# A change to a kernel

A Trainium2 kernel in raw Bass. Each change is traced through the code before it is run; then its result is given, and at the end why.

## The inputs

From the reference program:

~~~python
kernel_name = 'mk_hybrid_d2_jaxref_r8_12bae8'
~~~

The reference program's inputs, by name, type and shape:

~~~text
L0_attn_a_x: float32 [2, 512, 512]
L0_attn_a_w_q: float32 [512, 512]
L0_attn_a_w_k: float32 [512, 512]
L0_attn_a_w_v: float32 [512, 512]
L0_attn_a_w_o: float32 [512, 512]
L0_attn_b_W_in: float32 [2048, 512]
L0_attn_b_conv_w: float32 [1024, 4]
L0_attn_b_conv_b: float32 [1024]
L0_attn_b_W_x: float32 [64, 1024]
L0_attn_b_W_dt: float32 [1024, 32]
L0_attn_b_b_dt: float32 [1024]
L0_attn_b_A_log: float32 [1024, 16]
L0_attn_b_D: float32 [1024]
L0_attn_b_W_out: float32 [512, 1024]
L0_ffn_w_gate: float32 [1376, 512]
L0_ffn_b_gate: float32 [1376]
L0_ffn_w_up: float32 [1376, 512]
L0_ffn_b_up: float32 [1376]
L0_ffn_w_down: float32 [512, 1376]
L0_ffn_b_down: float32 [512]
L1_attn_a_wq: float32 [4096, 512]
L1_attn_a_wk: float32 [1024, 512]
L1_attn_a_wv: float32 [1024, 512]
L1_attn_a_wo: float32 [512, 4096]
L1_attn_b_w_gate: float32 [1376, 512]
L1_attn_b_w_up: float32 [1376, 512]
L1_attn_b_w_down: float32 [512, 1376]
L1_ffn_route_w: float32 [8, 512]
L1_ffn_A: float32 [8, 16, 512]
L1_ffn_Bw: float32 [8, 512, 16]
~~~

## The kernel

This version passes the check below. Parts that the changes do not touch are left out, as marked.

~~~python
from contextlib import ExitStack
import numpy as np
import concourse.bass as bass
from concourse import mybir
F32 = mybir.dt.float32
F32R = mybir.dt.float32r
I32 = mybir.dt.int32
BF16 = mybir.dt.bfloat16
ALU = mybir.AluOpType
ACT = mybir.ActivationFunctionType
AX = mybir.AxisListType
P = 128
B, L, H = 2, 512, 512
TT, HC = L // P, H // P
INTER = 1376
FK = -(-INTER // P)
D_IN, N_ST, R_DT, K_CONV = 1024, 16, 32, 4
DT = D_IN // P
A_HEADS, A_DK = 32, 16
G_KV, G_REP, G_HD = 8, 4, 128
GH = G_KV * G_REP
SYS, IMG = 35, 107
E, R_LORA = 8, 16
EW = E * R_LORA + E
A_QUADS = A_HEADS // 4
A_ROWS = 3 * A_DK
A_LAG = 6
A_VW = 32
BITS = 5
ARENA = 19300
TOPK = INTER // 2
TK_W = [512, 512, INTER - 1024]
LN_EPS, RMS_EPS = 1e-5, 1e-6
RING, RING_IN = 8, 4
HL = L // 2
QS = 8
NG = 4
SEG = HL + 1
G_RING = 3
def unit_names():
    names = [("aq", m) for m in range(HC)] + [("ak", m) for m in range(HC)]
    names += [("av", c) for c in range(HC)] + [("ao", c) for c in range(HC)]
    names += [(w, k) for k in range(FK) for w in ("fg", "fu", "fd")]
    names += [(w, i) for i in range(DT) for w in ("mx", "mg", "mo")]
    names += [("gv", i) for i in range(2 * HC)] + [("gk", g) for g in range(G_KV)]
    names += [(w, h) for h in range(G_KV * G_REP) for w in ("gq", "go")]
    names += [(w, j, c) for j in range(len(TK_W)) for w in ("tg", "tu") for c in range(HC)]
    names += [("td", k) for k in range(FK)]
    return names
UNIT_AT = {n: i for i, n in enumerate(unit_names())}
def schedule():
    s = []
    def ffn(b):
        s = []
        for k in range(FK + 1):
            s += [("fproj", b, k), ("fmul", b, k)] if k < FK else []
            s += [("fdown", b, k - 1)] if k else []
        return s
    def scan(b):
        return [("scan", b, half, i, q) for half in range(2) for i in range(DT) for q in range(N_ST // QS)]
    def back(b):
        return [("mback", b, i) for i in range(DT + 1)]
    def front(b):
        return [("mproj", b), ("mssm", b), ("mturn", b)]
    def mix(a, c):
        out, done = [], 0
        for n, item in enumerate(a):
            out.append(item)
            want = (n + 1) * len(c) // len(a)
            out += c[done:want]
            done = want
        return out
# ... lines 73 to 112 left out
def scan_group(b, half, i, g):
    return ((2 * b + half) * DT + i) * (N_ST // NG) + g
def columns(widths):
    at, out = 0, {}
    for name, w in widths:
        out[name] = (at, at + w)
        at += w
    return out, at
CONST, CONST_W = columns([("ident", P), ("mask", P), ("key_scale", P), ("cos", L), ("sin", L), ("rev", E)])
SMALL, SMALL_W = columns([("b_gate", FK), ("b_up", FK), ("conv_w", DT * K_CONV), ("conv_b", DT), ("b_dt", DT), ("D", DT),
                          ("A_log", DT * N_ST), ("W_x", DT * 64), ("W_dt", D_IN), ("route_A", HC * (E * R_LORA + E)), ("Bw", H)])
SEMS = """const_in small_in bdown_in x_in_0 x_in_1 x_out unit_in_0 unit_in_1 unit_in_2 unit_in_3
unit_hi unit_split unit_used consts_ready eps_set negA_exp dve_step act_step x_added
ln_stat ln_sqrt ln_rows ln_turned ln_hi ln_lo
a_proj a_hi a_lo a_stack_out_0 a_stack_out_1 a_stack_in_0 a_stack_in_1 a_stack_in_2 a_v a_v_kept a_ones a_kept_ones
a_scores a_max a_max_split a_max_turned a_max_rows a_max_in_0 a_max_in_1 a_ones_in a_scores_T a_exp a_values a_quad_kept a_quad_turned a_normed o_turned o_hi o_lo a_out
f_gate f_up f_gated f_mul f_split f_acc
m_proj m_pad_zero m_pad m_conv m_silu m_ssm m_ssm_kept m_rms_in m_rms_sqrt m_rows m_turned m_rows_kept m_bc_out m_bc_in_0 m_bc_in_1
m_dt_pre m_dt_exp m_dt_ln m_dt_clip m_dt_sub m_dtx m_dA m_u m_h m_hc m_y m_y_kept
g_v g_v_kept g_k g_q g_swap g_cos g_rot g_roped g_q_high g_k_split g_q_split g_scores g_shift g_exp g_p g_turned g_pT_act g_pT_dve
g_values g_hi g_lo g_out
l_h l_read l_wh l_turned l_kept l_out
k_bits k_cand k_count k_mask k_gate k_up k_silu k_up_kept k_abs k_masked k_turned k_hi k_lo k_acc
""".split()
def added_by_row(items):
    per = dict(attn_out=TT, gqa=TT * G_KV, lora=TT, topk=TT)
    total, done = 0, {}
    for it in items:
        n = per.get(it[0], 0)
        if it[0] == "fdown" and it[2] == FK - 1 or it[0] == "mback" and it[2] == DT:
            n = TT
        total += n
        done[it[1]] = total if n else done.get(it[1], 0)
    return done
def hybrid_layers(nc, x_d, units_d, const_d, small_d, bdown_d, out_d):
# ... lines 148 to 152 left out
    for it in items:
        first_unit.append(n)
        n += len(item_units(it))
    with ExitStack() as ctx:
        def sb(name, shape, dt=F32):
            return ctx.enter_context(nc.sbuf_tensor(name, shape, dt))
        s = {n: ctx.enter_context(nc.semaphore(n)) for n in SEMS}
# ... lines 160 to 183 left out
        f_g = sb("f_g", [P, 512])
        f_s = sb("f_s", [P, 512])
        f_hi = sb("f_hi", [P, 2, 512], F32R)
        f_lo = sb("f_lo", [P, 2, 512], F32R)
# ... lines 188 to 190 left out
        def cut(stage, words, parts=1, dt=F32):
            at = cuts.get(stage, 0)
            cuts[stage] = at + words
            base, size = areas["rows" if stage in ("n", "l", "m_rows") else "stages"]
            assert cuts[stage] <= size, (stage, cuts[stage])
            t = nc.alloc_sbuf_tensor_at(f"{stage}_{at}", [P, words * 4 // mybir.dt.size(dt)], dt, offset=base + 4 * at, align_bytes=4)
            return t[:, :] if parts == 1 else t[:, :].rearrange("p (a c) -> p a c", a=parts)
# ... lines 198 to 213 left out
        m_e, m_l, m_dt = cut("m_rows", 2 * HL, 2), cut("m_rows", 2 * HL, 2), cut("m_rows", 4 * HL, 4)
        m_v, m_dtx = cut("m", 2 * HL, 2), cut("m", 2 * HL, 2)
        m_dA, m_st = cut("m", 2 * NG * SEG, 2 * NG), cut("m", G_RING * NG * SEG, G_RING * NG)
# ... lines 217 to 249 left out
        ps = ctx.enter_context(nc.psum_tensor("ps", [P, 8, 512], F32))
        def col(name, lo=0, hi=None):
            a, b = (CONST if name in CONST else SMALL)[name]
            t = const if name in CONST else small
            return t[:, a + lo:(a + hi if hi is not None else b)]
        def across(ap, n):
            return ap.unsqueeze(ap.ndim).broadcast_to(list(ap.shape) + [n])
        ident = col("ident")
        stack_d = nc.dram_tensor("stack_scratch", (B, 2, 3, A_HEADS, A_DK, L), F32, kind="Internal").ap()
        bc_d = nc.dram_tensor("bc_scratch", (B, 2 * N_ST, L), F32, kind="Internal").ap()
        def counting(eng, step=None):
            made, seen, uses = {}, {}, {}
            def did(ins, sem=None):
                sem = step if sem is None else sem
                ins.then_inc(sem, 1)
                made[sem.name] = made.get(sem.name, 0) + 1
                eng.wait_ge(sem, made[sem.name])
            def go(ins, sem=None):
                sem = step if sem is None else sem
                ins.then_inc(sem, 1)
                made[sem.name] = made.get(sem.name, 0) + 1
            def own(sem, back):
                if made.get(sem.name, 0) > back:
                    eng.wait_ge(sem, made[sem.name] - back)
            def need(sem, k=1):
                seen[sem.name] = seen.get(sem.name, 0) + k
                eng.wait_ge(sem, seen[sem.name])
            def reuse(name, sem, depth=1, step=1):
                uses[name] = uses.get(name, 0) + 1
                if uses[name] > depth:
                    eng.wait_ge(sem, step * (uses[name] - depth))
            def f_reuse():
                uses["f"] = uses.get("f", 0) + 1
                if uses["f"] > 2:
                    eng.wait_ge(s["unit_used"], down_units[uses["f"] - 3] + 1)
            def skip_f():
                uses["f"] = uses.get("f", 0) + 1
# ... lines 287 to 294 left out
            def load_units(upto):
                while at["u"] < min(upto, len(order)):
                    u = at["u"]
                    if u >= RING_IN:
                        sp.wait_ge(s["unit_split"], u - RING_IN + 1)
                    sp.dma_start(w_in[:, u % RING_IN], units_d[UNIT_AT[order[u]]]).then_inc(unit_in[u % RING_IN], 16)
                    at["u"] += 1
            def load_bc(b, half, q):
                for r in (q * QS, q * QS + 4, N_ST + q * QS, N_ST + q * QS + 4):
                    sp.dma_start(m_bc[:, r:r + 4], bc_d[b, r:r + 4, half * HL:(half + 1) * HL].partition_broadcast(P))\
                        .then_inc(bc_in[q], 16)
# ... lines 306 to 319 left out
                                c["need"](sem)
# ... lines 321 to 327 left out
                    def load_quad(j):
                        if j > 2:
                            sp.wait_ge(s["a_scores_T"], 4 * A_HEADS * b + 16 * (j - 2))
                        for qk, dst in ((0, a_q), (1, a_k)):
                            for h in range(4):
                                row = h % 2 * 64
                                sp.dma_start(dst[row:row + A_ROWS, j % 3 * 2 + h // 2].bitcast(F32), stack_d[b, qk, :, 4 * j + h])\
                                    .then_inc(stack_in[j % 3], 16)
# ... lines 336 to 374 left out
            def split_units(upto):
                while at["u"] < min(upto, len(order)):
                    u = at["u"]
                    raw, r = w_in[:, u % RING_IN], u % RING
                    pool.wait_ge(unit_in[u % RING_IN], 16 * (u // RING_IN + 1))
                    if u >= RING:
                        pool.wait_ge(s["unit_used"], u - RING + 1)
                    c["did"](nc.gpsimd.tensor_scalar(w_hi[:, r], raw, 1.0, 1.0, ALU.mult, ALU.mult), s["unit_hi"])
                    c["did"](nc.gpsimd.tensor_tensor(w_lo[:, r], raw, w_hi[:, r].bitcast(F32), ALU.subtract), s["unit_split"])
                    at["u"] += 1
# ... lines 385 to 389 left out
                        c["did"](nc.gpsimd.tensor_tensor(k_s[:, t], k_u[:, t], k_abs[:, t], ALU.mult), s["k_masked"])
# ... lines 391 to 399 left out
                        c["did"](nc.gpsimd.tensor_tensor(sw, sw, col("sin"), ALU.mult), s["g_rot"])
# ... lines 401 to 404 left out
                            c["did"](nc.gpsimd.tensor_tensor(g_q_lo[:, r], g_qk[:, r], g_q_hi[:, r].bitcast(F32), ALU.subtract), s["g_q_split"])
# ... lines 406 to 410 left out
        def _(pe):
            c = counting(pe)
            need = c["need"]
            T = nc.tensor
            drains, drained = {}, {}
            at = {"u": 0, "owed": 0, "stacks": [0, 0, 0], "maxima": [0, 0], "ones": 0}
            def claim(bank, sem):
                if bank in drained:
                    pe.wait_ge(*drained[bank])
                drains[sem.name] = drains.get(sem.name, 0) + 1
                drained[bank] = (sem, drains[sem.name])
                return ps[:, bank]
            def mm(out, lhsT, rhs, start, stop, sem=None):
                ins = T.matmul(out, lhsT, rhs, start=start, stop=stop)
                if sem is not None:
                    ins.then_inc(sem, 1)
                elif at["owed"]:
                    ins.then_inc(s["unit_used"], at["owed"])
                    at["owed"] = 0
            def mm3(out, lhi, llo, rhi, rlo, start, stop, sem=None):
                mm(out, llo, rhi, start, False)
                mm(out, lhi, rlo, False, False)
                mm(out, lhi, rhi, False, stop, sem)
            def turn(out, in_, sem=None):
                ins = T.transpose(out, in_, ident)
                if sem is not None:
                    ins.then_inc(sem, 1)
            def unit(name, ahead=0):
                u = at["u"] + ahead
                assert order[u] == name, (order[u], name)
                pe.wait_ge(s["unit_split"], u + 1)
                return w_hi[:, u % RING], w_lo[:, u % RING]
            def release(k=1):
                at["u"] += k
                at["owed"] += k
            def project(bank_ap, name, b, sem):
                hi, lo = unit(name)
                for k in range(HC):
                    w = slice(k * P, (k + 1) * P)
                    mm3(bank_ap, hi[:, w], lo[:, w], hT_hi[:, b, k], hT_lo[:, b, k], k == 0, k == HC - 1,
                        sem if k == HC - 1 else None)
                release()
            def rows(bank_ap, names, src_hi, src_lo, t, width, sem):
                for k in range(HC):
                    hi, lo = unit(names[k], k)
                    w = slice(t * P, (t + 1) * P)
                    mm3(bank_ap[:, 0:width], src_hi[:, k, w], src_lo[:, k, w], hi[:, 0:width], lo[:, 0:width],
                        k == 0, k == HC - 1, sem if k == HC - 1 else None)
            def turn_tiles(src, turned, drain):
                for k in range(HC):
                    o = claim(k, drain)
                    for t in range(TT):
                        turn(o[:, t * P:(t + 1) * P], src[:, t, k * P:(k + 1) * P], turned if t == TT - 1 else None)
            def ln(b):
                need(s["ln_rows"], TT)
                turn_tiles(xn, s["ln_turned"], s["ln_lo"])
                need(s["ln_lo"], HC)
            def attn_qkv(b):
                for w in ("aq", "ak"):
                    for m in range(HC):
                        project(claim(4 + m % 2, s["a_lo"]), (w, m), b, s["a_proj"])
                for t in range(TT):
                    rows(claim(t, s["a_v_kept"]), [("av", k) for k in range(HC)], hT_hi[:, b], hT_lo[:, b], t, H, s["a_v"])
                release(HC)
                need(s["a_v_kept"], TT)
            def attn_heads(b):
                if b == 0:
                    need(s["a_kept_ones"], 2 * TT)
                def maxima(k):
                    j, bank = k // TT - 1, 6 + (k // TT - 1) % 2
                    if k % TT == 0 and 0 <= j < A_QUADS:
                        need(s["a_max_split"])
                        turn(claim(bank, s["a_max_rows"])[0:32, 0:P], a_max_hl[:, j % 2].bitcast(F32), s["a_max_turned"])
                for k in range(TT * A_QUADS + A_LAG + 3):
# ... lines 485 to 524 left out
                    if kQ >= 0 and kQ % TT == 0:
                        o = claim(6 + kQ // TT % 2, s["a_normed"])
                        for t in range(TT):
                            turn(o[:, t * P:(t + 1) * P], a_quad[:, t * P:(t + 1) * P], s["a_quad_turned"] if t == TT - 1 else None)
            def attn_out(b):
                need(s["a_normed"], A_HEADS // 4)
                turn_tiles(a_o, s["o_turned"], s["o_lo"])
                need(s["o_lo"], HC)
                for t in range(TT):
                    rows(claim(4 + t % 2, s["x_added"]), [("ao", k) for k in range(HC)], a_oT_hi, a_oT_lo, t, H, s["a_out"])
                release(HC)
            def down(name, k, last, split, acc, kp=P):
                need(split)
                hi, lo = unit(name)
                for t in range(TT):
                    if k == 0:
                        claim(t, s["x_added"])
                    w = slice(t * P, (t + 1) * P)
                    mm3(ps[:, t], f_hi[0:kp, k % 2, w], f_lo[0:kp, k % 2, w], hi[0:kp], lo[0:kp], k == 0, k == last,
                        acc if k == last else None)
                release()
            def fproj(b, k):
                project(claim(4, s["f_gated"]), ("fg", k), b, s["f_gate"])
                project(claim(5, s["f_mul"]), ("fu", k), b, s["f_up"])
            def fdown(b, k):
                down(("fd", k), k, FK - 1, s["f_split"], s["f_acc"])
            def mproj(b):
                for i in range(DT):
                    project(claim(4 + i % 2, s["m_pad"]), ("mx", i), b, s["m_proj"])
            def mssm(b):
                need(s["m_silu"], DT)
                claim(6, s["m_ssm_kept"])
                for t in range(TT):
                    for i in range(DT):
                        mm(ps[:, 6, t * 64:(t + 1) * 64], m_xs[:, i, t * P:(t + 1) * P], col("W_x", i * 64, (i + 1) * 64),
                           i == 0, i == DT - 1, s["m_ssm"] if (t, i) == (TT - 1, DT - 1) else None)
            def mturn(b):
                need(s["m_rows"])
                o = claim(7, s["m_rows_kept"])
                for t in range(TT):
                    turn(o[0:64, t * P:(t + 1) * P], m_ssm[:, t], s["m_turned"] if t == TT - 1 else None)
            def scan_first(b):
                need(s["m_rows_kept"])
            def scan(b, half, i, q):
                def time_steps(i):
                    o = claim(6, s["m_dt_clip"])
                    for r in range(2):
                        mm(o[:, r * HL:(r + 1) * HL], col("W_dt", (i + r) * P, (i + r + 1) * P)[0:R_DT],
                           m_ssmT[0:R_DT, half * HL:(half + 1) * HL], True, True, s["m_dt_pre"] if r else None)
                if (half, i, q) == (0, 0, 0):
                    scan_first(b)
                if (i, q) == (0, 0):
                    time_steps(0)
                if q == 0:
                    if i % 2 and i + 1 < DT:
                        time_steps(i + 1)
                    claim(7, s["m_y_kept"])
                for g in range(q * QS // NG, (q + 1) * QS // NG):
                    need(s["m_hc"])
                    slot = scan_group(b, half, i, g) % G_RING * NG
                    for r in range(NG):
                        st = g * NG + r
                        mm(ps[:, 7, 0:HL], ident, m_st[:, slot + r, 1:SEG], st == 0, st == N_ST - 1, s["m_y"] if r == NG - 1 else None)
            def mback(b, i):
                if i < DT:
                    project(claim(4 + i % 2, s["f_gated"]), ("mg", i), b, s["f_gate"])
                    drains[s["f_mul"].name] += 1
                if i:
                    down(("mo", i - 1), i - 1, DT - 1, s["f_split"], s["f_acc"])
# ... lines 594 to 598 left out
                def claim_rope(bank):
                    o = claim(bank, s["g_swap"])
                    drains["g_swap"] += 1
                    drained[bank] = (s["g_swap"], drains["g_swap"])
                    return o
# ... lines 604 to 627 left out
                def turns(h, t):
                    need(s["g_p"])
                    o = claim(4 + t % 2, s["g_pT_act"] if t else s["g_pT_dve"])
                    for kt in range(t + 1):
                        turn(o[:, kt * P:(kt + 1) * P], g_p[t][:, kt * P:(kt + 1) * P], s["g_turned"] if kt == t else None)
                def values(h):
                    need(s["g_pT_act"], TT - 1)
                    need(s["g_pT_dve"])
                    o = claim(6, s["g_lo"])
                    for kt in range(TT):
                        mm(o[:, kt * P:], g_v[:, kt, h // G_REP * P:(h // G_REP + 1) * P], g_pT[:, kt, kt * P:],
                           kt == 0, kt == TT - 1, s["g_values"] if kt == TT - 1 else None)
                def out_rows(g, tiles):
                    if 0 in tiles:
                        need(s["g_lo"], G_REP)
                    for t in tiles:
                        o = claim(g_out_bank[t], s["x_added"])
                        for r in range(G_REP):
                            hi, lo = unit(("go", g * G_REP + r), r)
                            w = slice(t * P, (t + 1) * P)
                            mm3(o, g_a_hi[:, r, w], g_a_lo[:, r, w], hi, lo, r == 0, r == G_REP - 1,
                                s["g_out"] if r == G_REP - 1 else None)
                    if TT - 1 in tiles:
                        release(G_REP)
# ... lines 652 to 701 left out
            for n, it in enumerate(items):
                if n == 1:
                    pe.wait_ge(s["small_in"], 16)
                    pe.wait_ge(s["consts_ready"], 1)
                if it[0] in stages:
                    stages[it[0]](*it[1:])
        @block.scalar
        def _(act):
            c = counting(act, s["act_step"])
            did, go, need, reuse = c["did"], c["go"], c["need"], c["reuse"]
            A = nc.scalar.activation
            heads_done = {"g": 0, "swap": 0, "counts": 0}
            def ln(b):
                need(s["ln_stat"])
                did(A(sd[:, :], mv[:, :, 1], ACT.Sqrt, bias=eps[:, 0:1]), s["ln_sqrt"])
                for k in range(HC):
                    need(s["ln_turned"])
                    did(A(hT_hi[:, b, k], ps[:, k], ACT.Copy), s["ln_hi"])
            def attn_qkv(b):
                for m in range(2 * HC):
                    need(s["a_proj"])
                    reuse(f"a_hi{m % 2}", stack_out[m % 2], 1, 3 * 16)
                    did(A(a_hi[:, m % 2], ps[:, 4 + m % 2], ACT.Copy), s["a_hi"])
                for t in range(TT):
                    need(s["a_v"])
                    did(A(a_v[:, t].rearrange("p (h d) -> p h d", h=A_HEADS)[:, :, 0:A_DK], ps[:, t].rearrange("p (h d) -> p h d", h=A_HEADS), ACT.Copy),
                        s["a_v_kept"])
            def attn_heads(b):
                def maxima(k):
                    j, bank = k // TT - 1, 6 + (k // TT - 1) % 2
                    if k % TT == 0 and 0 <= j < A_QUADS:
                        need(s["a_max_turned"])
                        reuse(f"max_in{j % 2}", max_in[j % 2], 1, 2 * 16)
                        go(A(a_max_T[0:32, j % 2], ps[0:32, bank, 0:P], ACT.Copy), s["a_max_rows"])
                for k in range(TT * A_QUADS + A_LAG + 3):
                    kQ = k - A_LAG - 5
                    if kQ >= 0 and kQ % TT == 0:
                        quad = kQ // TT
                        act.wait_ge(s["a_values"], TT * (A_QUADS * b + quad + 1))
                        reuse("a_quad", s["a_quad_turned"])
                        go(A(a_quad, ps[:, 6 + quad % 2], ACT.Copy), s["a_quad_kept"])
                    kT = k - A_LAG
                    for pair in range(2):
                        if 0 <= kT < TT * A_QUADS:
                            if kT > 1 or b:
                                act.wait_ge(s["a_values"], TT * A_QUADS * b + max(kT - 1, 0))
                            for h in range(2):
                                need(s["a_scores_T"])
                                go(A(a_pT[:, kT % 2 * 4 + pair * 2 + h], ps[:, 4 + h], ACT.Exp, scale=A_DK ** -0.5), s["a_exp"])
                        if pair == 0:
                            maxima(k)
            def attn_out(b):
                for k in range(HC):
                    need(s["o_turned"])
                    did(A(a_oT_hi[:, k], ps[:, k], ACT.Copy), s["o_hi"])
            def fmul(b, k):
                need(s["f_gate"])
                reuse("f_g", s["f_mul"])
                did(A(f_g[:, :], ps[:, 4], ACT.Silu, bias=col("b_gate", k, k + 1)), s["f_gated"])
            def mproj(b):
                need(s["m_pad_zero"])
                for i in range(DT + 1):
                    if i < DT:
                        need(s["m_proj"])
                        reuse("m_pad", s["m_conv"], 2)
                        did(A(m_pad[:, i % 2, K_CONV - 1:K_CONV - 1 + L], ps[:, 4 + i % 2], ACT.Copy), s["m_pad"])
                    if i:
                        need(s["m_conv"])
                        did(A(m_xs[:, i - 1], m_acc[:, (i - 1) % 2], ACT.Silu), s["m_silu"])
            def mssm(b):
                need(s["m_rms_in"])
                did(A(m_rms, m_rms, ACT.Sqrt, bias=eps[:, 1:2]), s["m_rms_sqrt"])
            def mturn(b):
                need(s["m_turned"])
                did(A(m_ssmT[0:64, :], ps[0:64, 7], ACT.Copy), s["m_rows_kept"])
            def scan(b, half, i, q):
                def time_steps(i):
                    need(s["m_dt_pre"])
                    reuse("m_e", s["m_dt_sub"])
                    for r in range(2):
                        did(A(m_e[:, r], ps[:, 6, r * HL:(r + 1) * HL], ACT.Abs, bias=col("b_dt", i + r, i + r + 1)))
                    did(A(m_e, m_e, ACT.Exp, scale=-1.0), s["m_dt_exp"])
                    did(A(m_l, m_e, ACT.Ln, bias=1.0), s["m_dt_ln"])
                if (i, q) == (0, 0):
                    time_steps(0)
                if q == 0 and i % 2 == 0:
                    need(s["m_dtx"])
                for g in range(q * QS // NG, (q + 1) * QS // NG):
                    n = scan_group(b, half, i, g)
                    if n >= 2:
                        act.wait_ge(s["m_h"], n - 1)
                    for r in range(NG):
                        st = i * N_ST + g * NG + r
                        go(A(m_dA[:, n % 2 * NG + r, 1:SEG], m_dt[:, i % 4], ACT.Exp, scale=negA[:, st:st + 1]), s["m_dA"])
                if q == 0 and i % 2 and i + 1 < DT:
                    time_steps(i + 1)
            def mback(b, i):
                if i < DT:
                    need(s["f_gate"])
                    reuse("f_g", s["f_mul"])
                    did(A(f_g[:, :], ps[:, 4 + i % 2], ACT.Silu), s["f_gated"])
            def gqa(b):
                for half in range(2):
                    for t in range(TT):
                        need(s["g_v"])
                        did(A(g_v[:, t, half * 512:(half + 1) * 512], ps[:, t], ACT.Copy), s["g_v_kept"])
                def swap(bank):
                    need(s["g_cos"])
                    reuse("g_sw", s["g_roped"], 2)
                    sw = g_sw[:, heads_done["swap"] % 2]
                    heads_done["swap"] += 1
                    did(A(sw[0:64, :], ps[64:128, bank], ACT.Copy), s["g_swap"])
                    did(A(sw[64:128, :], ps[0:64, bank], ACT.Copy), s["g_swap"])
                def exp(t):
                    bank, at_s = g_bank[t]
                    if t % 2 == 0:
                        need(s["g_shift"])
                    if heads_done["g"]:
                        act.wait_ge(s["g_turned"], heads_done["g"] * TT)
                    did(A(g_p[t], g_s0 if t == 0 else ps[:, bank, at_s:at_s + (t + 1) * P], ACT.Exp, bias=g_sh[:, t:t + 1],
                          scale=G_HD ** -0.5, accum_out=g_sum[:, t:t + 1]), s["g_exp"])
                def keep_turned(t):
                    act.wait_ge(s["g_turned"], heads_done["g"] * TT + t + 1)
                    if heads_done["g"]:
                        act.wait_ge(s["g_values"], heads_done["g"])
                    did(A(g_pT[:, 0:t + 1, t * P:(t + 1) * P], ps[:, 4 + t % 2, 0:(t + 1) * P].rearrange("p (a c) -> p a c", c=P),
                          ACT.Copy), s["g_pT_act"])
                def keep_values(h):
                    need(s["g_values"])
                    if h % G_REP == 0:
                        reuse("g_a_hi", s["g_out"], 1, TT)
                    did(A(g_a_hi[:, h % G_REP], ps[:, 6], ACT.Copy), s["g_hi"])
                swap(3)
                swap(7)
                swap(7)
                for h in range(GH):
                    exp(0)
                    exp(1)
                    late = h % G_REP == 1 and h > 1
                    if h and not late:
                        keep_values(h - 1)
                    exp(2)
                    exp(3)
                    if late:
                        keep_values(h - 1)
                    keep_turned(1)
                    keep_turned(2)
                    if h + 2 < GH:
                        swap(7)
                    if (h + 3) % G_REP == 0 and h + 3 < GH:
                        swap(3)
                    keep_turned(3)
                    heads_done["g"] += 1
                keep_values(GH - 1)
            def lora(b):
                need(s["l_turned"])
                did(A(l_whT, ps[:, 6], ACT.Copy), s["l_kept"])
            def topk(b):
# ... lines 860 to 867 left out
                def one_bit(counts, cands):
                    act.wait_ge(s["k_cand"], cands + 1)
                    for r in range(2):
                        A(k_sign[:, r * INTER:(r + 1) * INTER], k_abs[:, 2 + r], ACT.Sign, bias=k_cand.bitcast(F32)[:, 2 + r:3 + r], scale=-1.0,
                          accum_out=k_sum[:, r:r + 1]).then_inc(s["k_count"], 1)
                    act.wait_ge(s["k_count"], counts + 2)
                one_bit(first, first // 2)
                with act.Fori(0, 30 // BITS) as r:
                    for j in range(BITS):
                        one_bit(r * (2 * BITS) + (first + 2 + 2 * j), r * BITS + (first // 2 + 1 + j))
                heads_done["counts"] += 62
                for k in range(FK):
                    kp = min(P, INTER - k * P)
                    need(s["k_turned"])
                    c["f_reuse"]()
                    did(A(f_hi[0:kp, k % 2], ps[0:kp, 4 + k % 2], ACT.Copy), s["k_hi"])
            stages = dict(ln=ln, attn_qkv=attn_qkv, attn_heads=attn_heads, attn_out=attn_out, fmul=fmul, mproj=mproj, mssm=mssm, mturn=mturn,
                          scan=scan, mback=mback, gqa=gqa, lora=lora, topk=topk)
            act.wait_ge(s["eps_set"], 2)
            for n, it in enumerate(items):
                if n == 1:
                    act.wait_ge(s["small_in"], 16)
                    did(A(negA[:, :], col("A_log"), ACT.Exp), s["negA_exp"])
                    act.wait_ge(s["consts_ready"], 1)
                if it[0] == "fmul" or it[0] == "mback" and it[2] < DT:
                    c["skip_f"]()
                if it[0] in stages:
                    stages[it[0]](*it[1:])
        @block.vector
        def _(dve):
            c = counting(dve, s["dve_step"])
            did, go, need, reuse = c["did"], c["go"], c["need"], c["reuse"]
            V = nc.vector
            done = {"g": 0, "bits": 0, "cands": 0, "swap": 0}
            own, held = c["own"], []
            def split(hi, lo, src, sem):
                did(V.tensor_copy(hi, src))
                did(V.tensor_tensor(lo, src, hi.bitcast(F32), ALU.subtract), sem)
            def add_rows(b, t, bank):
                go(V.tensor_tensor(x[:, b, t], x[:, b, t], ps[:, bank], ALU.add), s["x_added"])
            def ln(b):
                own(s["x_added"], 0)
                for t in range(TT):
                    go(V.bn_stats(stat[:, t], x[:, b, t]))
                own(s["dve_step"], 0)
                for t in range(TT - 1):
                    go(V.bn_aggr(mv[:, t], stat[:, t]))
                did(V.bn_aggr(mv[:, TT - 1], stat[:, TT - 1]), s["ln_stat"])
                need(s["ln_sqrt"])
                did(V.reciprocal(sd[:, :], sd[:, :]))
                for t in range(TT):
                    go(V.tensor_scalar(xn[:, t], x[:, b, t], mv[:, t, 0:1], sd[:, t:t + 1], ALU.subtract, ALU.mult), s["ln_rows"])
                for k in range(HC):
                    need(s["ln_hi"])
                    go(V.tensor_tensor(hT_lo[:, b, k], ps[:, k], hT_hi[:, b, k].bitcast(F32), ALU.subtract), s["ln_lo"])
            def attn_qkv(b):
                if b == 0:
                    heads = a_v.rearrange("p t (h d) -> p t h d", h=A_HEADS)
                    for t in range(TT):
                        go(V.memset(heads[:, t, :, A_DK:A_DK + 1], 1.0), s["a_kept_ones"])
                        go(V.memset(heads[:, t, :, A_DK + 1:A_VW], 0.0), s["a_kept_ones"])
                for m in range(2 * HC):
                    need(s["a_hi"])
                    reuse(f"a_lo{m % 2}", stack_out[m % 2], 1, 3 * 16)
                    did(V.tensor_tensor(a_lo[:, m % 2], ps[:, 4 + m % 2], a_hi[:, m % 2].bitcast(F32), ALU.subtract), s["a_lo"])
            def norm(quad):
                need(s["a_quad_turned"])
                o = ps[:, 6 + quad % 2].rearrange("p (t h d) -> p t h d", t=TT, h=4)
                did(V.reciprocal(a_inv.rearrange("p (t h) -> p t h", t=TT), o[:, :, :, A_DK]))
                did(V.tensor_tensor(a_o[:, :, 64 * quad:64 * quad + 64].rearrange("p t (h d) -> p t h d", h=4), o[:, :, :, 0:A_DK],
                                    across(a_inv.rearrange("p (t h) -> p t h", t=TT), A_DK), ALU.mult), s["a_normed"])
            def attn_heads(b):
                go(V.memset(a_quad, 1.0), s["a_ones"])
                for k in range(TT * A_QUADS + A_LAG + 3):
# ... lines 942 to 945 left out
                    if j < A_QUADS:
# ... lines 947 to 952 left out
                        if r == TT - 1:
# ... lines 954 to 958 left out
                            go(V.scalar_tensor_tensor(hl[:, :, 1], top, -1.0, hl[:, :, 0].bitcast(F32), ALU.mult, ALU.subtract), s["a_max_split"])
            def attn_out(b):
                for k in range(HC):
                    need(s["o_hi"])
                    did(V.tensor_tensor(a_oT_lo[:, k], ps[:, k], a_oT_hi[:, k].bitcast(F32), ALU.subtract), s["o_lo"])
                for t in range(TT):
                    need(s["a_out"])
                    add_rows(b, t, 4 + t % 2)
            def add_accumulators(b, acc):
                for t in range(TT):
                    need(acc)
                    add_rows(b, t, t)
            def fmul(b, k):
                if k == 0:
                    for t in range(TT):
                        did(V.tensor_tensor(x[:, b, t], x[:, b, t], bdown[:, :], ALU.add))
                need(s["f_gated"])
                need(s["f_up"])
                did(V.scalar_tensor_tensor(f_s[:, :], ps[:, 5], col("b_up", k, k + 1), f_g[:, :], ALU.add, ALU.mult), s["f_mul"])
                c["f_reuse"]()
                split(f_hi[:, k % 2], f_lo[:, k % 2], f_s[:, :], s["f_split"])
            def fdown(b, k):
                if k == FK - 1:
                    add_accumulators(b, s["f_acc"])
            def mproj(b):
                did(V.memset(m_pad[:, :, 0:K_CONV - 1], 0.0), s["m_pad_zero"])
                for i in range(DT):
                    need(s["m_pad"])
                    if i >= 2:
                        dve.wait_ge(s["m_silu"], b * DT + i - 1)
                    acc = m_acc[:, i % 2]
                    w = [col("conv_w", i * K_CONV + j, i * K_CONV + j + 1) for j in range(K_CONV)]
                    did(V.tensor_scalar(acc, m_pad[:, i % 2, 0:L], w[0], col("conv_b", i, i + 1), ALU.mult, ALU.add))
                    for j in range(1, K_CONV):
                        did(V.scalar_tensor_tensor(acc, m_pad[:, i % 2, j:j + L], w[j], acc, ALU.mult, ALU.add),
                            s["m_conv"] if j == K_CONV - 1 else None)
            def mssm(b):
                need(s["m_ssm"])
                did(V.tensor_copy(m_ssm, ps[:, 6, 0:TT * 64].rearrange("p (t f) -> p t f", t=TT)), s["m_ssm_kept"])
# ... lines 998 to 1003 left out
                need(s["m_rms_sqrt"])
                did(V.reciprocal(m_rms, m_rms))
                for k, (lo, hi) in enumerate(parts):
                    did(V.tensor_tensor(m_ssm[:, :, lo:hi], m_ssm[:, :, lo:hi], across(m_rms[:, k * TT:(k + 1) * TT], hi - lo),
                                        ALU.mult), s["m_rows"] if k == 2 else None)
            def scan(b, half, i, q):
                tokens = slice(half * HL, (half + 1) * HL)
                def time_steps_1(i):
                    need(s["m_dt_exp"])
                    for r in range(2):
                        go(V.tensor_scalar(m_dt[:, i % 4 + r], ps[:, 6, r * HL:(r + 1) * HL], col("b_dt", i + r, i + r + 1), 0.0,
                                           ALU.add, ALU.max), s["m_dt_clip"] if r else None)
                    did(V.tensor_scalar(m_v, m_e, 1.0, 1.0, ALU.add, ALU.subtract))
                    did(V.tensor_tensor(m_v, m_v, m_e, ALU.subtract))
                def time_steps_2(i):
                    dt = m_dt[:, i % 4:i % 4 + 2]
                    need(s["m_dt_ln"])
                    did(V.tensor_tensor(m_v, m_l, m_v, ALU.subtract), s["m_dt_sub"])
                    did(V.tensor_tensor(dt, dt, m_v, ALU.add))
                    did(V.tensor_tensor(m_dtx, dt, m_xs[:, i:i + 2, tokens], ALU.mult), s["m_dtx"])
                def skip():
                    pi, ptokens = held.pop()
                    y = m_xs[:, pi, ptokens]
                    need(s["m_y"], N_ST // NG)
                    did(V.scalar_tensor_tensor(y, y, col("D", pi, pi + 1), ps[:, 7, 0:HL], ALU.mult, ALU.add), s["m_y_kept"])
                def inputs(half, i, g):
                    n = scan_group(b, half, i, g)
                    slot = n % G_RING * NG
                    if n >= G_RING:
                        dve.wait_ge(s["m_y"], n - G_RING + 1)
                    if i == 0:
                        dve.wait_ge(bc_in[g * NG // QS], 16 * 4 * (2 * b + half + 1))
                    if half:
                        at = i * N_ST + g * NG
                        go(V.tensor_copy(m_st[:, slot:slot + NG, 0:1], m_last[:, at:at + NG].unsqueeze(2)))
                    go(V.tensor_tensor(m_st[:, slot:slot + NG, 1:SEG], m_dtx[:, i % 2].unsqueeze(1).broadcast_to([P, NG, HL]),
                                       m_bc[:, g * NG:(g + 1) * NG], ALU.mult), s["m_u"])
                def following(g):
                    at = (half * DT + i) * (N_ST // NG) + g + 1
                    return at // (DT * N_ST // NG), at // (N_ST // NG) % DT, at % (N_ST // NG)
# ... lines 1044 to 1050 left out
                for g in range(q * QS // NG, (q + 1) * QS // NG):
# ... lines 1052 to 1054 left out
                    if q == 1 and i % 2 and i + 1 < DT:
                        if g == QS // NG:
                            time_steps_1(i + 1)
                        else:
                            time_steps_2(i + 1)
                    dve.wait_ge(s["m_dA"], NG * (n + 1))
                    own(s["dve_step"], 0)
                    states = m_st[:, slot:slot + NG].rearrange("p a t -> p (a t)")
# ... lines 1063 to 1076 left out
                if q == N_ST // QS - 1:
                    held.append((i, tokens))
                    if (half, i) == (1, DT - 1):
                        skip()
            def mback(b, i):
                if i < DT:
                    need(s["f_gated"])
                    did(V.tensor_tensor(f_s[:, :], m_xs[:, i], f_g[:, :], ALU.mult), s["f_mul"])
                    c["f_reuse"]()
                    split(f_hi[:, i % 2], f_lo[:, i % 2], f_s[:, :], s["f_split"])
                else:
                    add_accumulators(b, s["f_acc"])
            def gqa(b):
                def times_cos(out, bank, sem):
                    need(sem)
                    did(V.tensor_tensor(out, ps[:, bank], col("cos"), ALU.mult), s["g_cos"])
                def rope(out, part):
                    need(s["g_rot"])
                    did(V.tensor_tensor(out, part, g_sw[:, done["swap"] % 2], ALU.add), s["g_roped"])
                    done["swap"] += 1
                def rope_k(g):
                    rope(g_kk, g_kc)
                    k0, g = g_kk[:, 0:P], g % 2
                    did(V.tensor_copy(g_k0_hi[:, g], k0))
                    did(V.tensor_tensor(g_k0_lo[:, g], k0, g_k0_hi[:, g].bitcast(F32), ALU.subtract))
                    go(V.tensor_scalar(g_kk[:, 0:SYS], g_kk[:, 0:SYS], 0.5, None, ALU.mult))
                    did(V.tensor_scalar(g_kk[:, SYS:IMG], g_kk[:, SYS:IMG], 1.5, None, ALU.mult))
                    split(g_k_hi[:, g], g_k_lo[:, g], g_kk, s["g_k_split"])
                def rope_q(h):
                    reuse("g_qk", s["g_q_split"], 2)
                    rope(g_qk[:, h % 2], g_qc)
                    did(V.tensor_copy(g_q_hi[:, h % 2], g_qk[:, h % 2]), s["g_q_high"])
                def top(t, src=None):
                    bank, at_s = g_bank[t]
                    return V.reduce_max(g_max[:, t:t + 1], ps[:, bank, at_s:at_s + (t + 1) * P] if src is None else src, AX.X)
                def shifts(t):
                    pair = slice(t, t + 2)
                    did(V.tensor_scalar(g_sh[:, pair], g_max[:, pair], -G_HD ** -0.5, None, ALU.mult), s["g_shift"])
                def norms(t):
                    need(s["g_exp"], 2)
                    did(V.reciprocal(g_inv[:, t:t + 2], g_sum[:, t:t + 2]))
                    go(V.tensor_scalar(g_p[t], g_p[t], g_inv[:, t:t + 1], None, ALU.mult), s["g_p"])
                    go(V.tensor_scalar(g_p[t + 1], g_p[t + 1], g_inv[:, t + 1:t + 2], None, ALU.mult), s["g_p"])
                def keep_turned(t):
                    dve.wait_ge(s["g_turned"], done["g"] * TT + t + 1)
                    if done["g"]:
                        dve.wait_ge(s["g_values"], done["g"])
                    did(V.tensor_copy(g_pT[:, 0:t + 1, t * P:(t + 1) * P],
                                      ps[:, 4 + t % 2, 0:(t + 1) * P].rearrange("p (a c) -> p a c", c=P)), s["g_pT_dve"])
                def values_low(h):
                    need(s["g_hi"])
                    did(V.tensor_tensor(g_a_lo[:, h % G_REP], ps[:, 6], g_a_hi[:, h % G_REP].bitcast(F32), ALU.subtract), s["g_lo"])
                def add(t):
                    need(s["g_out"])
                    add_rows(b, t, g_out_bank[t])
# ... lines 1132 to 1190 left out
            def topk(b):
# ... lines 1192 to 1217 left out
                def next_bits(shift, steps):
                    V.tensor_scalar(k_bit, k_bit, shift, None, ALU.logical_shift_right).then_inc(s["k_bits"], 1)
                    dve.wait_ge(s["k_bits"], steps + 1)
# ... lines 1221 to 1242 left out
                for t in range(TT):
                    th = thr[:, t:t + 1]
                    did(V.tensor_scalar(k_junk[:, 0], k_abs[:, t], th, None, ALU.is_lt, ALU.add, accum_out=k_cnt[:, t:t + 1]))
                    did(V.tensor_scalar(k_drop[:, t:t + 1], k_cnt[:, t:t + 1], -1.0, TOPK + 0.5, ALU.mult, ALU.add))
                    did(V.tensor_scalar(k_eq, k_abs[:, t], th, None, ALU.is_equal))
                    did(V.tensor_tensor_scan(k_s[:, t], k_eq, k_eq, 0.0, ALU.add, ALU.max))
                    did(V.scalar_tensor_tensor(k_eq, k_s[:, t], k_drop[:, t:t + 1], k_eq, ALU.is_gt, ALU.mult))
                    did(V.scalar_tensor_tensor(k_abs[:, t], k_abs[:, t], th, k_eq, ALU.is_gt, ALU.add), s["k_mask"])
                for k in range(FK):
                    kp = min(P, INTER - k * P)
                    need(s["k_hi"])
                    c["f_reuse"]()
                    go(V.tensor_tensor(f_lo[0:kp, k % 2], ps[0:kp, 4 + k % 2], f_hi[0:kp, k % 2].bitcast(F32), ALU.subtract), s["k_lo"])
                add_accumulators(b, s["k_acc"])
            stages = dict(ln=ln, attn_qkv=attn_qkv, attn_heads=attn_heads, attn_out=attn_out, fmul=fmul, fdown=fdown, mproj=mproj, mssm=mssm,
                          scan=scan, mback=mback, gqa=gqa, lora=lora, topk=topk)
            did(V.memset(eps[:, 0:1], LN_EPS), s["eps_set"])
            did(V.memset(eps[:, 1:2], RMS_EPS), s["eps_set"])
            dve.wait_ge(x_in[0], 16)
            for n, it in enumerate(items):
                if n == 1:
                    dve.wait_ge(s["const_in"], 16)
                    dve.wait_ge(s["small_in"], 16)
                    dve.wait_ge(s["bdown_in"], 16)
                    dve.wait_ge(x_in[1], 16)
                    did(V.tensor_copy(ident_r[:, :], ident))
                    did(V.tensor_copy(mask_r[:, :], col("mask")))
                    split(ra_hi[:, :], ra_lo[:, :], col("route_A"), None)
                    dve.wait_ge(s["negA_exp"], 1)
# ... lines 1272 to 1275 left out
    def out_tile(m, rows):
        part = np.zeros((P, H), np.float32)
        part[:rows.shape[0]] = rows
        return part.T.reshape(HC, P, P).transpose(1, 0, 2).reshape(P, HC * P)
    def in_rows(cols):
        part = np.zeros((P, 512), np.float32)
        part[:cols.shape[1], :cols.shape[0]] = cols.T
        return part
# ... lines 1284 to 1303 left out
    def put(name, v):
        c[:, slice(*CONST[name])] = v
# ... lines 1306 to 1318 left out
    def put(name, v):
        a, b = SMALL[name]
        c[:v.shape[0], a:b] = v.reshape(v.shape[0], -1)
    def by_tile(v, n):
        pad = np.zeros((n * P,) + v.shape[1:], np.float32)
        pad[:v.shape[0]] = v
        return pad.reshape((n, P) + v.shape[1:]).swapaxes(0, 1)
    put("b_gate", by_tile(w["L0_ffn_b_gate"], FK))
    put("b_up", by_tile(w["L0_ffn_b_up"], FK))
    put("conv_w", by_tile(w["L0_attn_b_conv_w"], DT))
    put("conv_b", by_tile(w["L0_attn_b_conv_b"], DT))
    put("b_dt", by_tile(w["L0_attn_b_b_dt"], DT))
# ... lines 1331 to 1338 left out
def kernel(**inputs):
# ... lines 1340 to 1350 left out
    args = [nc.dram_tensor(n, a.shape, mybir.dt.from_np(a.dtype), kind="ExternalInput").ap() for n, a in arrays.items()]
    out = nc.dram_tensor("out", (B, L, H), F32, kind="ExternalOutput").ap()
# ... lines 1353 to 1356 left out
~~~

## The check

Each version is built for the chip and then run in the instruction-level simulator with its race detector on. The run must end, and the outputs must be finite and agree with the reference within bounds. A version can fail by a data race, a semaphore race, a deadlock, NaN or inf, wrong values, a read of memory that it has not written, or a refusal by the build. The simulator fills memory that was never written with NaN and refuses most reads of bytes that still belong to an earlier tile.

## Change 1, to the kernel above

~~~diff
--- before.py
+++ after.py
@@ -55,6 +55,7 @@
         for k in range(FK + 1):
             s += [("fproj", b, k), ("fmul", b, k)] if k < FK else []
             s += [("fdown", b, k - 1)] if k else []
+            s += [("fsplit", b, k)] if k < FK else []
         return s
     def scan(b):
         return [("scan", b, half, i, q) for half in range(2) for i in range(DT) for q in range(N_ST // QS)]
@@ -126,7 +127,7 @@
 ln_stat ln_sqrt ln_rows ln_turned ln_hi ln_lo
 a_proj a_hi a_lo a_stack_out_0 a_stack_out_1 a_stack_in_0 a_stack_in_1 a_stack_in_2 a_v a_v_kept a_ones a_kept_ones
 a_scores a_max a_max_split a_max_turned a_max_rows a_max_in_0 a_max_in_1 a_ones_in a_scores_T a_exp a_values a_quad_kept a_quad_turned a_normed o_turned o_hi o_lo a_out
-f_gate f_up f_gated f_mul f_split f_acc
+f_gate f_up f_gated f_mul f_high f_split f_acc
 m_proj m_pad_zero m_pad m_conv m_silu m_ssm m_ssm_kept m_rms_in m_rms_sqrt m_rows m_turned m_rows_kept m_bc_out m_bc_in_0 m_bc_in_1
 m_dt_pre m_dt_exp m_dt_ln m_dt_clip m_dt_sub m_dtx m_dA m_u m_h m_hc m_y m_y_kept
 g_v g_v_kept g_k g_q g_swap g_cos g_rot g_roped g_q_high g_k_split g_q_split g_scores g_shift g_exp g_p g_turned g_pT_act g_pT_dve
@@ -568,6 +569,8 @@
             def scan(b, half, i, q):
                 def time_steps(i):
                     o = claim(6, s["m_dt_clip"])
+                    drains["m_dt_clip"] += 1
+                    drained[6] = (s["m_dt_clip"], drains["m_dt_clip"])
                     for r in range(2):
                         mm(o[:, r * HL:(r + 1) * HL], col("W_dt", (i + r) * P, (i + r + 1) * P)[0:R_DT],
                            m_ssmT[0:R_DT, half * HL:(half + 1) * HL], True, True, s["m_dt_pre"] if r else None)
@@ -711,6 +714,7 @@
             did, go, need, reuse = c["did"], c["go"], c["need"], c["reuse"]
             A = nc.scalar.activation
             heads_done = {"g": 0, "swap": 0, "counts": 0}
+            uses = {"mul": 0}
             def ln(b):
                 need(s["ln_stat"])
                 did(A(sd[:, :], mv[:, :, 1], ACT.Sqrt, bias=eps[:, 0:1]), s["ln_sqrt"])
@@ -758,6 +762,11 @@
                 need(s["f_gate"])
                 reuse("f_g", s["f_mul"])
                 did(A(f_g[:, :], ps[:, 4], ACT.Silu, bias=col("b_gate", k, k + 1)), s["f_gated"])
+                uses["mul"] += 1
+            def fsplit(b, k):
+                act.wait_ge(s["f_mul"], uses["mul"])
+                c["f_reuse"]()
+                go(A(f_hi[:, k % 2], f_s[:, :], ACT.Copy), s["f_high"])
             def mproj(b):
                 need(s["m_pad_zero"])
                 for i in range(DT + 1):
@@ -782,6 +791,9 @@
                         did(A(m_e[:, r], ps[:, 6, r * HL:(r + 1) * HL], ACT.Abs, bias=col("b_dt", i + r, i + r + 1)))
                     did(A(m_e, m_e, ACT.Exp, scale=-1.0), s["m_dt_exp"])
                     did(A(m_l, m_e, ACT.Ln, bias=1.0), s["m_dt_ln"])
+                    c["own"](s["m_dA"], 0)
+                    for r in range(2):
+                        go(A(m_dt[:, i % 4 + r], ps[:, 6, r * HL:(r + 1) * HL], ACT.Relu, bias=col("b_dt", i + r, i + r + 1)), s["m_dt_clip"])
                 if (i, q) == (0, 0):
                     time_steps(0)
                 if q == 0 and i % 2 == 0:
@@ -800,6 +812,7 @@
                     need(s["f_gate"])
                     reuse("f_g", s["f_mul"])
                     did(A(f_g[:, :], ps[:, 4 + i % 2], ACT.Silu), s["f_gated"])
+                uses["mul"] += 1
             def gqa(b):
                 for half in range(2):
                     for t in range(TT):
@@ -881,7 +894,7 @@
                     need(s["k_turned"])
                     c["f_reuse"]()
                     did(A(f_hi[0:kp, k % 2], ps[0:kp, 4 + k % 2], ACT.Copy), s["k_hi"])
-            stages = dict(ln=ln, attn_qkv=attn_qkv, attn_heads=attn_heads, attn_out=attn_out, fmul=fmul, mproj=mproj, mssm=mssm, mturn=mturn,
+            stages = dict(ln=ln, attn_qkv=attn_qkv, attn_heads=attn_heads, attn_out=attn_out, fmul=fmul, fsplit=fsplit, mproj=mproj, mssm=mssm, mturn=mturn,
                           scan=scan, mback=mback, gqa=gqa, lora=lora, topk=topk)
             act.wait_ge(s["eps_set"], 2)
             for n, it in enumerate(items):
@@ -889,7 +902,7 @@
                     act.wait_ge(s["small_in"], 16)
                     did(A(negA[:, :], col("A_log"), ACT.Exp), s["negA_exp"])
                     act.wait_ge(s["consts_ready"], 1)
-                if it[0] == "fmul" or it[0] == "mback" and it[2] < DT:
+                if it[0] == "mback" and it[2] < DT:
                     c["skip_f"]()
                 if it[0] in stages:
                     stages[it[0]](*it[1:])
@@ -974,9 +987,13 @@
                         did(V.tensor_tensor(x[:, b, t], x[:, b, t], bdown[:, :], ALU.add))
                 need(s["f_gated"])
                 need(s["f_up"])
-                did(V.scalar_tensor_tensor(f_s[:, :], ps[:, 5], col("b_up", k, k + 1), f_g[:, :], ALU.add, ALU.mult), s["f_mul"])
+                own(s["f_split"], 0)
+                go(V.scalar_tensor_tensor(f_s[:, :], ps[:, 5], col("b_up", k, k + 1), f_g[:, :], ALU.add, ALU.mult), s["f_mul"])
+            def fsplit(b, k):
+                own(s["f_mul"], 0)
+                need(s["f_high"])
                 c["f_reuse"]()
-                split(f_hi[:, k % 2], f_lo[:, k % 2], f_s[:, :], s["f_split"])
+                go(V.tensor_tensor(f_lo[:, k % 2], f_s[:, :], f_hi[:, k % 2].bitcast(F32), ALU.subtract), s["f_split"])
             def fdown(b, k):
                 if k == FK - 1:
                     add_accumulators(b, s["f_acc"])
@@ -1010,15 +1027,13 @@
                 tokens = slice(half * HL, (half + 1) * HL)
                 def time_steps_1(i):
                     need(s["m_dt_exp"])
-                    for r in range(2):
-                        go(V.tensor_scalar(m_dt[:, i % 4 + r], ps[:, 6, r * HL:(r + 1) * HL], col("b_dt", i + r, i + r + 1), 0.0,
-                                           ALU.add, ALU.max), s["m_dt_clip"] if r else None)
                     did(V.tensor_scalar(m_v, m_e, 1.0, 1.0, ALU.add, ALU.subtract))
                     did(V.tensor_tensor(m_v, m_v, m_e, ALU.subtract))
                 def time_steps_2(i):
                     dt = m_dt[:, i % 4:i % 4 + 2]
                     need(s["m_dt_ln"])
                     did(V.tensor_tensor(m_v, m_l, m_v, ALU.subtract), s["m_dt_sub"])
+                    need(s["m_dt_clip"], 2)
                     did(V.tensor_tensor(dt, dt, m_v, ALU.add))
                     did(V.tensor_tensor(m_dtx, dt, m_xs[:, i:i + 2, tokens], ALU.mult), s["m_dtx"])
                 def skip():
@@ -1254,7 +1269,7 @@
                     c["f_reuse"]()
                     go(V.tensor_tensor(f_lo[0:kp, k % 2], ps[0:kp, 4 + k % 2], f_hi[0:kp, k % 2].bitcast(F32), ALU.subtract), s["k_lo"])
                 add_accumulators(b, s["k_acc"])
-            stages = dict(ln=ln, attn_qkv=attn_qkv, attn_heads=attn_heads, attn_out=attn_out, fmul=fmul, fdown=fdown, mproj=mproj, mssm=mssm,
+            stages = dict(ln=ln, attn_qkv=attn_qkv, attn_heads=attn_heads, attn_out=attn_out, fmul=fmul, fsplit=fsplit, fdown=fdown, mproj=mproj, mssm=mssm,
                           scan=scan, mback=mback, gqa=gqa, lora=lora, topk=topk)
             did(V.memset(eps[:, 0:1], LN_EPS), s["eps_set"])
             did(V.memset(eps[:, 1:2], RMS_EPS), s["eps_set"])
~~~

### Trace

1. The hunks, in order.
   - `ffn(b)` gains `("fsplit", b, k)` after `fdown(k-1)`, for k < FK = 11.
   - SEMS gains `f_high`.
   - PE `time_steps` adds one to `drains["m_dt_clip"]` and rewrites `drained[6]` (bank 6).
   - ACT gets `uses = {"mul": 0}`, a count in `fmul`, and a new `fsplit` writing `f_hi[:, k % 2]` from `f_s`.
   - ACT `time_steps` gains `own(m_dA, 0)` and two Relu writes of `m_dt[:, i % 4 + r]` from bank 6.
   - ACT `mback` gains `uses["mul"] += 1`.
   - The ACT stage table gains `fsplit`, and `skip_f` no longer covers `fmul`.
   - DVE `fmul` waits on its own `f_split`, issues `f_s` with `go`, and moves the split to `fsplit`, where only `f_lo` is written.
   - DVE `time_steps_1` loses the clip, `time_steps_2` gains `need(s["m_dt_clip"], 2)`, and the DVE stage table gains `fsplit`.

2. Schedule. The order is k=0: fproj 0, fmul 0, fsplit 0. k=1: fproj 1, fmul 1, fdown 0, fsplit 1. k=10: fproj 10, fmul 10, fdown 9, fsplit 10. k=11: fdown 10. Each `fdown(k)` therefore follows `fsplit(k)`. `item_units` is left out, so its treatment of the new name is not visible; `fmul` is also an item that consumes no PE unit. The printed dispatch on ACT and PE, `if it[0] in stages`, skips a name an engine lacks.

3. Does bank 6 free at the right count? `claim(6, m_dt_clip)` adds 1 and the new line adds 1, so the first call stores (m_dt_clip, 2), the second 4. ACT increments once per Relu, r = 0 and 1, hence 2 per call. The bank's other reader, the Abs pair, ends through `did` before the Relus on the same queue. DVE no longer reads bank 6 in the printed time-step lines. The next `claim(6, ...)` waits for both Relus.

4. Are the Relu writes to `m_dt` ordered against older readers?
   - `time_steps` runs for i = 0, 2, 4, 6, giving slot pairs 0-1, 2-3, 0-1, 2-3. Writing pair 0-1 for i=4 happens in ACT item (i=3, q=0).
   - The old ACT readers are the exps of i = 0, 1; `c["own"](s["m_dA"], 0)` waits for every exp issued.
   - The old DVE accesses are the `dt` add and the `m_dtx` product of i=0. ACT passed `need(s["m_dtx"])` at (0, 0) and (2, 0).
   - At half 1, i=0, slots 0-1 were last used by i=4 and 5 of half 0. The same two waits cover them.

5. Do new readers see the Relu? `need(s["m_dt_clip"], 2)` waits for 2, then 4, then 6, before `V.tensor_tensor(dt, dt, m_v, ALU.add)`. ACT's own later exps for that pair come after `need(s["m_dtx"])`, which DVE posts after the add. Exps for the odd i still running use the other pair. Relu(ps + bias) equals the removed add-then-max with zero, and a [P, 1] bias operand is legal on ACT.

6. Can the moved clip block? PE gives `m_dt_pre` in (i odd, q=0); ACT then runs Abs, Exp, Ln and Relu in that same item. DVE reaches `time_steps_2` at q=1. ACT's `reuse("m_e", s["m_dt_sub"])` wants the previous subtraction, which DVE posts before the new clip wait. No cycle forms.

7. `f_s` write after read. `fmul(k+1)` writes `f_s` after `own(s["f_split"], 0)`. The last `f_split` comes from the `f_lo` subtract, issued after `need(s["f_high"])`, so both the ACT read and the DVE read are finished. `mback` writes `f_s` without that `own`, so is the last ffn subtract still open? `fdown(FK-1)` on DVE needs `f_acc`, which PE posts after `need(split)`; that closes it.

8. `f_s` read after write. ACT `fsplit` waits `f_mul` at `uses["mul"]`: 1 for k=0, 2 for k=1, 11 for k=10. DVE waits `own(s["f_mul"], 0)`. The Trainium skill's Vector engine page warns that same-engine read-after-write needs a semaphore, and this is one.

9. `f_hi` and `f_lo` reuse. ACT `f_reuse` replaces `skip_f` at one count per k, so indices stay level with DVE and with `mback`, `topk`. At k=2, uses is 3 and `down_units[0]` is awaited. PE posts that release on the first sem-less matmul after `fdown(0)`, no later than `fproj(2)`, which precedes `fsplit(2)`. PE reads both halves after `need(f_split)`, which implies `f_high`. No cycle: ACT awaits the earlier DVE `fmul`, DVE awaits ACT's `fsplit`.

10. The `mback` counter. The added line sits at the level of `if i < DT:`, not under it. `back(b)` has items i = 0..8, so `uses["mul"]` rises by 9 while DVE raises `f_mul` by 8. Is any `fsplit` after `mback(b, 8)`? If so, ACT would ask for one `f_mul` too many: after ffn(0) and back(0), `fsplit(1, 0)` would wait for 11 + 9 + 1 = 21 with 20 posted. The 21st belongs after ACT's next `fmul`, hence a hang.

11. Which order holds? The end of `schedule` is left out. The printed parts bear on it. `ffn` and `back` both accumulate in banks 0-3 over their whole run, so they cannot interleave, while `scan` uses only 6 and 7 and mixes well with `ffn`. The `a_v` ones are set only for b == 0, which suggests both attentions run before the mamba area is used. `unit_names`, SEMS and SMALL all list ffn before mamba. That points to ffn(1) beside scan(0), before back(0). Then every `fsplit` precedes every `mback`, and the excess is never waited on, because `mback` uses `reuse("f_g", s["f_mul"])` with its own count. The order is inferred, not printed.

12. Remaining places. ACT's local `uses` does not touch the `uses` inside `counting`. ACT Copy into an F32R tile appears already for `hT_hi`. `f_reuse` on DVE in `topk` keeps its count. `claim(5, s["f_mul"])` on PE still counts one per `fmul`.

13. Weighing. The time-step move and the split are ordered by counts that agree. The riskiest new access is the Relu write of `m_dt`, closed by `own(s["m_dA"], 0)` with the earlier `need(s["m_dtx"])`. The one fault candidate is the extra `uses["mul"]`, which would hang only if an ffn follows a mamba back stage. The printed lines lean against that order, so the forecast is a pass, with a hang as the alternative.

Verdict before the run: it passes the check (chance of passing: 68 in 100).

### Result

The version deadlocked.

~~~text
DeadlockException: Deadlock detected!
simulate(): machine quiescent with 39 timeline(s) still parked — deadlock:
  Core 0: DVE waits for ACT, ACT waits for DVE.
  The program has branches, so an instruction said to be still to come may never run.
  Core 0: DVE is stuck at I-
~~~

## Trying a fix

Step 10 found it: `uses["mul"]` counts nine per `back`, `f_mul` eight. ACT's `fsplit` likely waits for one `f_mul` too many while DVE awaits `f_high`, matching the mutual wait in the cut message. Step 11's inferred order was likely wrong; the count belongs under `if i < DT:`.

~~~diff
--- before.py
+++ after.py
@@ -813,5 +813,5 @@
                     reuse("f_g", s["f_mul"])
                     did(A(f_g[:, :], ps[:, 4 + i % 2], ACT.Silu), s["f_gated"])
-                uses["mul"] += 1
+                    uses["mul"] += 1
             def gqa(b):
                 for half in range(2):
~~~

With the count under the condition, ACT adds one for each `f_mul` that DVE posts, so every `fsplit` waits for its own product in any order of ffn and back stages. No semaphore, tile or wait is added. What remains is a fault hidden behind the hang, such as a race on `f_hi` or `m_dt` at a left-out line. The traced waits cover the printed accesses, so a pass is likely. Chance of passing: 88 in 100.

The patched version passed the check.

The run confirms the extra count as the cause. Only `fsplit` reads it, so the one-line move could clear the hang only if some `fsplit` follows a `mback(b, DT)`. Which `fsplit` hung stays open, since `schedule` is partly left out and the trace only inferred that order. The patch cures the fault and gives up nothing of the change. The patched version was not run on a chip.

## Why change 1 failed

The rule that decides comes from the code: a `wait_ge` threshold must not exceed the increments that can come before it. Before the change ACT had no wait for the split: DVE wrote `f_s` and split it in the same `fmul`, and for the split ACT only called `skip_f`. A chip would be harmed too: the Trainium skill's page on debugging hangs names unsatisfiable semaphore waits as a cause.

The trace in hindsight. Step 10 found the fault and its arithmetic, 21 against 20. Step 11 then dismissed it: "Then every `fsplit` precedes every `mback`, and the excess is never waited on." That order was assumed from name listings and from accumulator banks, and the run of the patched version contradicts it. Banks 0-3 only forbid mixing `ffn` with `back` in time; they allow ffn(1) after back(0) just as well. Nor does setting the `a_v` ones for `b == 0` fix the order of the later stages.

The printed code gave a hint about order: PE's `mback` adds `drains[s["f_mul"].name] += 1` under `if i < DT:`, and in the printed lines only a later `claim(5, s["f_mul"])` uses that count, so an `fproj` after a `mback` is provided for. Step 13 should have ranked a proven miscount above a guessed order. Its statement that the split is ordered by "counts that agree" is false, since step 10 had just shown `uses["mul"]` running ahead of `f_mul`.

Step 9 closes with "No cycle: ACT awaits the earlier DVE `fmul`". That is false once ACT's count is one ahead: ACT then awaits a later `fmul`, and that closes the cycle. Of the deciding steps, 3, 5 and 7 hold.

To carry over. When a change adds a wait on a hand-kept count, match each added increment against the branch that posts the semaphore, including the extra last trip of a loop such as `range(DT + 1)`. Treat a count that runs ahead as a hang unless the code rules out a later wait on it, or shows that the missing increment can still come before that wait must pass.
